# A change to a kernel

A Trainium2 kernel in raw Bass. Each change is traced through the code before it is run; then its result is given, and at the end why.

## The kernel

This version passes the check below. Parts that the changes do not touch are left out, as marked.

~~~python
def build_block(nc, x_in, w_qkv, w_proj, b_proj, w_router, corr_bias, gate_w, up_w, down_w,
                sh_gate_w, sh_up_w, sh_down_w, cond, w_mod, out):
    import concourse.bass as bass
    from concourse import mybir
    from contextlib import ExitStack
    f32, i32, u32, bf16 = mybir.dt.float32, mybir.dt.int32, mybir.dt.uint32, mybir.dt.bfloat16
    ALU, ACT, AX = mybir.AluOpType, mybir.ActivationFunctionType, mybir.AxisListType
    P = 128
    B, N, C = x_in.shape
    T = B * N
    NT = T // P
    TB = NT // B
    GT = 4
    NG = TB // GT
    W = GT * P
    KC = C // P
    HD = 32
    NH = C // HD
    HH = NH // KC
    VE = HD + 1
    E, _, M = gate_w.shape
    M2 = 2 * M
    KD = M // 2
    SM = sh_gate_w.shape[1]
    SC = [(a, min(P, SM - a)) for a in range(0, SM, P)]
    TOPK, G, TOPG = 6, 8, 4
    EG = E // G
    NBLK = (T * TOPK - E) // P + E + 1
    NBLK += -NBLK % 4
    NCOL = E * NT + 1
    EMPTY = NCOL - 1
    LN_EPS, DIV_EPS, GUARD = 1e-5, 1e-15, 0.25
    LOW = -3.0e38
    x_v = x_in.rearrange("b (i p) c -> p (b i) c", p=P)
    out_v = out.rearrange("b (i p) c -> p (b i) c", p=P)
    ctx = ExitStack()
    with ctx:
        def sb(name, shape, dt=f32):
            return ctx.enter_context(nc.sbuf_tensor(name, shape, dt))
        def sem(name):
            return ctx.enter_context(nc.semaphore(name))
        def shared_part(region, width):
            at = [0]
            def take(n):
                a = at[0]
                at[0] += n
                assert at[0] <= width, (at[0], width)
                return region[:, a:a + n]
            return take
        h2_dram = nc.dram_tensor("h2_rows", (T, C), f32).ap()
        lists = nc.dram_tensor("pair_lists", (P * NCOL, 4), f32).ap()
        pair_rows = nc.dram_tensor("pair_rows", (T * TOPK, C), f32).ap()
# ... lines 53 to 55 left out
        EARLY = 24
# ... lines 57 to 60 left out
        X = sb("X", [P, NT, C])
# ... lines 62 to 77 left out
        iota_e = sb("iota_e", [P, E])
# ... lines 79 to 87 left out
        mapf = sb("mapf", [P, 4])
        iota_n = sb("iota_n", [P, NT])
        part = shared_part(down, 2 * E * C)
# ... lines 91 to 108 left out
        part = shared_part(gate_up[:, EARLY * KC * M2:], (E - EARLY) * KC * M2)
# ... lines 110 to 131 left out
        top_i = tmp[:, at:at + TB * 8].bitcast(u32).rearrange("p (i k) -> p i k", i=TB)
        at += TB * 8
        assert at <= KC * 6 * C
        part = shared_part(tok_buf, NT * C // 2)
        R = 4
        xg = part(R * C).rearrange("p (s c) -> p s c", s=R)
        xT = part(2 * C).rearrange("p (s k n) -> p s k n", s=2, k=KC)
        aT = part(2 * 2 * P).rearrange("p (s m n) -> p s m n", s=2, m=2)
        part = shared_part(tok_buf[:, NT * C // 2:], NT * C // 2)
        yw = part(R * C).rearrange("p (s c) -> p s c", s=R)
        act_g = part(2 * M).rearrange("p (s m) -> p s m", s=2)
        act = part(2 * M).rearrange("p (s m) -> p s m", s=2)
        map_i = part(2 * P)[0:1, :].bitcast(i32)
        more = yw.rearrange("p s c -> p (s c)")[:, 0:E * NT].rearrange("p (e n) -> p e n", e=E)
        seg = yw.rearrange("p s c -> p (s c)")[:, E * NT:(NT + 4) * E].rearrange("p (a e) -> p a e", a=4)
        tok_i = sb("tok_i", [P, R], i32)
        dest_i = sb("dest_i", [P, R], i32)
        pair_w = sb("pair_w", [P, R])
        part = shared_part(gate_up, E * KC * M2)
        ring = [part(TOPK * C).rearrange("p (k c) -> p k c", k=TOPK) for _ in range(4)]
        sums = [part(3 * C).rearrange("p (k c) -> p k c", k=3) for _ in range(2)]
        prod = [part(C) for _ in range(2)]
        banks = [ctx.enter_context(nc.psum_tensor(f"bank{i}", [P, 512], f32)) for i in range(8)]
        filled = [sem(f"bank{i}_filled") for i in range(8)]
        drained = [sem(f"bank{i}_drained") for i in range(8)]
# ... lines 157 to 159 left out
        consts = sem("constants_ready")
        pool_passed = sem("pool_passed_waits")
        dve_own, pool_own = sem("dve_own_steps"), sem("pool_own_steps")
        var_ready, rstd_ready, xn_ready, xb_ready = (sem(n) for n in ("var_ready", "rstd_ready", "xn_ready", "xb_ready"))
# ... lines 164 to 169 left out
        mapf_ready = sem("map_columns_ready")
        tok_listed, dest_listed = sem("block_tokens_ready"), sem("block_dests_ready")
        gathered = [sem(f"gathered{s}") for s in range(R)]
        scattered = [sem(f"scattered{s}") for s in range(R)]
        x_turned, xT_copied, gu_done, silu_done, act_done, act_turned, aT_copied, y_done, y_scaled = (
            sem(n) for n in ("x_turned", "xT_copied", "gate_up_done", "silu_done", "act_done", "act_turned", "aT_copied", "y_done", "y_scaled"))
# ... lines 176 to 179 left out
        def plan(key, bank):
            uses[bank] += 1
            use[key] = bank, uses[bank]
# ... lines 183 to 191 left out
        def plan_keys_values(b):
            for g in range(NG):
                for k in range(KC):
                    plan(("hT", b, g, k), k)
                for k in range(KC):
                    plan(("q", b, g, k), 2 + k)
                for i in range(GT):
                    plan(("kv", b, g * GT + i), 4 + i % 2)
            for k in range(KC):
                plan(("vk", b, k), 6 + k)
        def plan_attend(b):
            for g in range(NG):
                for k in range(KC):
                    plan(("num", b, g, k), 2)
                    plan(("den", b, g, k), 3)
                for i in range(GT):
                    plan(("proj", b, g * GT + i), 4 + i % 2)
        def plan_turn(b):
            for g in range(NG):
                for k in range(KC):
                    plan(("h2T", b, g, k), k)
            plan(("router", b), 2)
        def plan_ranks(b):
            plan(("ranks", b), 3)
        def plan_shared(b):
            for g in range(NG):
                for m in range(len(SC)):
                    plan(("sg", b, g, m), 2 * (m % 2))
                    plan(("su", b, g, m), 2 * (m % 2) + 1)
                for i in range(GT):
                    plan(("sd", b, g * GT + i), 4 + i % 2)
# ... lines 223 to 233 left out
        def of(key):
            return banks[use[key][0]]
        def fill(pe, key):
            bank, n = use[key]
            if n > 1:
                pe.wait_ge(drained[bank], n - 1)
            return banks[bank]
        def await_result(eng, key):
            bank, n = use[key]
            eng.wait_ge(filled[bank], n)
            return banks[bank]
        def full(key):
            return filled[use[key][0]]
        def free(key):
            return drained[use[key][0]]
        def await_computed(eng, key):
            eng.wait_ge(full(key), use[key][1])
        def await_read(eng, key):
            eng.wait_ge(free(key), use[key][1])
        def wait(eng, s, value):
            if not isinstance(value, int) or value > 0:
                eng.wait_ge(s, value)
        def blocks(eng, step):
            for i in range(R):
                step(i, 0, i)
            with eng.Fori(1, NBLK // R - 1) as turn:
                for c in range(R):
                    step(c, turn, c)
            for c in range(R):
                step(c, NBLK // R - 1, NBLK - R + c)
        block = ctx.enter_context(nc.Block())
        @block.sync
        def _(sp):
            sp.dma_start(c_row, cond).then_inc(ld_c, 16)
            sp.dma_start(wmod_sb, w_mod.rearrange("(k p) n -> p k n", p=P)).then_inc(ld_mod, 16)
            sp.dma_start(X[:, 0:GT, :], x_v[:, 0:GT, :]).then_inc(ld_x[0], 16)
            sp.dma_start(wqkv_raw, w_qkv.rearrange("(o p) c -> p o c", p=P)).then_inc(ld_qkv, 16)
            sp.dma_start(wproj_raw, w_proj.rearrange("(o p) c -> p o c", p=P)).then_inc(ld_proj, 16)
            sp.dma_start(bga[:, 0, :], b_proj.partition_broadcast(P)).then_inc(ld_proj, 16)
            for g in range(1, NT // GT):
                sp.dma_start(X[:, g * GT:(g + 1) * GT, :], x_v[:, g * GT:(g + 1) * GT, :]).then_inc(ld_x[g], 16)
            sp.dma_start(router[:, :, :], w_router.rearrange("(k p) e -> p k e", p=P)).then_inc(ld_route, 16)
            sp.dma_start(bias_bc[:, :], corr_bias.partition_broadcast(P)).then_inc(ld_route, 16)
            for a, w in enumerate((sh_gate_w, sh_up_w)):
                sp.dma_start(sh_gu[:, a, :, :], w.rearrange("(k p) m -> p k m", p=P)).then_inc(ld_sh, 16)
            for m, (a, n) in enumerate(SC):
                sp.dma_start(sh_dn[0:n, m, :], sh_down_w[a:a + n, :]).then_inc(ld_sh, 16)
            sp.wait_ge(consts, 7)
            sp.dma_start(lists_v, lists_sb[:, :]).then_inc(lists_clear, 16)
            def load_gate_up(e0, e1, s):
                for a, w in enumerate((gate_w, up_w)):
                    for k in range(KC):
                        sp.dma_start(gu_v[:, e0:e1, k, a * M:(a + 1) * M],
                                     w[e0:e1, k * P:(k + 1) * P, :].rearrange("e p m -> p e m")).then_inc(s, 16)
            for e in range(0, EARLY, 8):
                load_gate_up(e, e + 8, ld_early)
            for b in range(B):
                for g in range(NG):
                    sp.wait_ge(h2_ready, b * TB + (g + 1) * GT)
                    t = b * TB + g * GT
                    sp.dma_start(h2_tiles[:, t:t + GT, :], h2[:, g * GT:(g + 1) * GT, :]).then_inc(h2_stored, 16)
            sp.wait_ge(h2_stored, 16 * B * NG)
            await_computed(sp, ("h2T", B - 1, NG - 1, KC - 1))
            sp.wait_ge(recs_ready, B)
            for m in range(2):
                sp.dma_start(dn_v[0:KD, m, :].rearrange("p (e c) -> p e c", e=E),
                             down_w[:, m * KD:(m + 1) * KD, :].rearrange("e p c -> p e c")).then_inc(ld_late, 16)
            load_gate_up(EARLY, E, ld_late)
            sp.wait_ge(listed, 16 * NT * TOPK)
            sp.wait_ge(mapf_ready, 1)
            sp.dma_start(lists_sb[:, :], lists_v).then_inc(ld_lists, 16)
            for s in range(R):
                sp.wait_ge(scattered[s], 16 * NBLK // R)
            for t in range(NT):
                if t >= 4:
                    sp.wait_ge(summed, t - 3)
                sp.dma_start(ring[t % 4].rearrange("p k c -> p (k c)"), pairs_v[:, t, :]).then_inc(fetched[t % 4], 16)
                if t % 4 == 3 and t > 4:
                    sp.wait_ge(out_ready, t - 3)
                    sp.dma_start(out_v[:, t - 7:t - 3, :], X[:, t - 7:t - 3, :]).then_inc(stored, 16)
            sp.wait_ge(out_ready, NT)
            sp.dma_start(out_v[:, NT - 4:NT, :], X[:, NT - 4:NT, :]).then_inc(stored, 16)
            sp.wait_ge(stored, 16 * NT // 4)
        @block.gpsimd
        def _(pool):
            done = [0]
            def link(ins):
                done[0] += 1
                ins.then_inc(pool_own, 1)
                pool.wait_ge(pool_own, done[0])
            link(nc.gpsimd.memset(ident[:, :], 0.0))
            nc.gpsimd.affine_select(out=ident[:, :], in_=ident[:, :], compare_op=ALU.not_equal, fill=1.0,
# ... lines 326 to 330 left out
            nc.gpsimd.iota(iota_e[:, :], [[1, E]], base=0, channel_multiplier=0,
                           allow_small_or_imprecise_dtypes=True).then_inc(consts, 1)
            nc.gpsimd.iota(iota_p[:, :], [[1, 1]], base=0, channel_multiplier=1,
                           allow_small_or_imprecise_dtypes=True).then_inc(consts, 1)
            nc.gpsimd.memset(vv[:, :, :, HD:VE], 1.0).then_inc(consts, 1)
            link(nc.gpsimd.memset(lists_sb[:, :], 0.0))
            nc.gpsimd.iota(lists_sb[:, :].rearrange("p (n w) -> p n w", w=4)[:, :, 1:2], [[0, NCOL]],
                           base=T * TOPK, channel_multiplier=1,
                           allow_small_or_imprecise_dtypes=True).then_inc(consts, 1)
            link(nc.gpsimd.memset(recs[:, :, :, :], 0.0))
            nc.gpsimd.iota(recs[:, :, :, 0], [[P, NT], [0, TOPK]], base=0, channel_multiplier=1,
                           allow_small_or_imprecise_dtypes=True)
            nc.gpsimd.iota(recs[:, :, :, 1], [[P * TOPK, NT], [1, TOPK]], base=0, channel_multiplier=TOPK,
                           allow_small_or_imprecise_dtypes=True).then_inc(consts, 1)
            nc.gpsimd.memset(used[:, :], 0.0)
            nc.gpsimd.iota(iota_n[:, :], [[P, NT]], base=0, channel_multiplier=0,
                           allow_small_or_imprecise_dtypes=True).then_inc(consts, 1)
            nc.gpsimd.memset(nd, 0.0).then_inc(consts, 1)
            def power(out_ap, var_ap, n):
                link(nc.gpsimd.tensor_scalar(out_ap, var_ap, LN_EPS, None, ALU.add))
                return nc.gpsimd.tensor_tensor(out_ap, out_ap, half[:, 0:n], ALU.pow)
            pool.wait_ge(consts, 10)
            for g in range(NT // GT):
                a, z = g * GT, (g + 1) * GT
                pool.wait_ge(var_ready, z)
                power(rstd[:, a:z], mv[:, a:z, 1], GT).then_inc(rstd_ready, 1)
            pool.wait_ge(wpT_ready, 1)
            for t in range(NT):
                pool.wait_ge(xn_ready, t + 1)
                nc.gpsimd.tensor_tensor(X[:, t, :], X[:, t, :], bga[:, t // TB, :], ALU.add).then_inc(xb_ready, 1)
            def second_norm(b):
                for g in range(NG):
                    a = b * TB + g * GT
                    pool.wait_ge(var2_ready, a + GT)
                    power(rstd2[:, a:a + GT], mv2[:, a:a + GT, 1], GT).then_inc(rstd2_ready, 1)
                    for i in range(g * GT, (g + 1) * GT):
                        pool.wait_ge(xn2_ready, b * TB + i + 1)
                        link(nc.gpsimd.tensor_tensor(h2[:, i, :], h2[:, i, :], rows[:, b, 2, :], ALU.mult))
                        nc.gpsimd.tensor_tensor(h2[:, i, :], h2[:, i, :], rows[:, b, 1, :], ALU.add).then_inc(h2_ready, 1)
            def list_pairs(a, z):
                pool.wait_ge(recs_ready, a // TB + 1)
                if a == 0:
                    pool.wait_ge(lists_clear, 16)
                for t in range(a, z):
                    for k in range(TOPK):
                        nc.gpsimd.indirect_dma_start(
                            out=lists, out_offset=bass.IndirectOffsetOnAxis(ap=rows_i[:, t, k:k + 1], axis=0),
                            in_=recs[:, t, k, :], in_offset=None).then_inc(listed, 16)
            second_norm(0)
            list_pairs(0, TB // 2)
            second_norm(1)
            list_pairs(TB // 2, TB)
            list_pairs(TB, NT)
            pool.wait_ge(h2_stored, 16 * B * NG)
            await_computed(pool, ("sd", 0, TB - 1))
            def gather(s, turn):
                wait(pool, tok_listed, R * turn + s + 1)
                if not isinstance(turn, int) or turn > 0:
                    pool.wait_ge(x_turned, R * (turn - 1) + s + 1)
                pool.sem_inc(pool_passed, 1)
                nc.gpsimd.indirect_dma_start(
                    out=xg[:, s, :], out_offset=None, in_=h2_dram,
                    in_offset=bass.IndirectOffsetOnAxis(ap=tok_i[:, s:s + 1], axis=0)).then_inc(gathered[s], 16)
            for s in range(R):
                gather(s, 0)
            def step(c, turn, i):
                if not isinstance(turn, int) or turn < NBLK // R - 1:
                    gather(c, turn + 1)
                pool.wait_ge(y_scaled, R * turn + c + 1)
                pool.sem_inc(pool_passed, 1)
                nc.gpsimd.indirect_dma_start(
                    out=pair_rows, out_offset=bass.IndirectOffsetOnAxis(ap=dest_i[:, c:c + 1], axis=0),
                    in_=yw[:, c, :], in_offset=None, bounds_check=T * TOPK - 1,
                    oob_is_err=False).then_inc(scattered[c], 16)
            blocks(pool, step)
            for t in range(NT):
                pool.wait_ge(summed, t + 1)
                link(nc.gpsimd.tensor_tensor(prod[t % 2], sums[t % 2][:, 0, :], gb[:, t // TB, :], ALU.mult))
                nc.gpsimd.tensor_tensor(X[:, t, :], X[:, t, :], prod[t % 2], ALU.add).then_inc(out_ready, 1)
        @block.scalar
        def _(act_e):
            ps = await_result(act_e, ("c",))
            nc.scalar.activation(csT, ps[:, 0:KC * B].rearrange("p (k b) -> p k b", k=KC),
                                 ACT.Silu).then_inc(free(("c",)), 1)
            def keys_values(b):
                for g in range(NG):
                    n = b * NG + g
                    for k in range(KC):
                        ps = await_result(act_e, ("hT", b, g, k))
                        if n == 0 and k == 0:
                            await_read(act_e, ("modT",))
                        nc.scalar.activation(hT[:, k, :], ps[:, :], ACT.Identity, bias=modT[:, k, b:b + 1],
                                             scale=modT[:, KC + k, b:b + 1]).then_inc(free(("hT", b, g, k)), 1)
                    if b >= 1 and g == 0:
                        await_computed(act_e, ("den", b - 1, NG - 1, KC - 1))
                    for k in range(KC):
                        ps = await_result(act_e, ("q", b, g, k))
                        nc.scalar.activation(qT[:, k, g * W:(g + 1) * W], ps[:, :], ACT.Relu).then_inc(free(("q", b, g, k)), 1)
                    for i in range(GT):
                        t = b * TB + g * GT + i
                        key = ("kv", b, g * GT + i)
                        ps = await_result(act_e, key)
                        if t >= 2:
                            if (t - 2) % TB == TB - 1:
                                await_computed(act_e, ("vk", (t - 2) // TB, KC - 1))
                            else:
                                act_e.wait_ge(kv_used, t - 1 - (t - 2) // TB)
                        if t == 0:
                            act_e.wait_ge(consts, 10)
                        nc.scalar.activation(kk[:, t % 2, :], ps[:, 0:C], ACT.Relu)
                        nc.scalar.activation(vv[:, t % 2, :, 0:HD], ps[:, C:2 * C].rearrange("p (h e) -> p h e", h=NH),
                                             ACT.Copy).then_inc(free(key), 1)
            def turned(b):
                for g in range(NG):
                    for k in range(KC):
                        key = ("h2T", b, g, k)
                        ps = await_result(act_e, key)
                        nc.scalar.activation(h2T[:, b, k, g * W:(g + 1) * W], ps[:, :], ACT.Copy).then_inc(free(key), 1)
                key = ("router", b)
                ps = await_result(act_e, key)
                if b == 1:
                    act_e.wait_ge(recs_ready, 1)
                nc.scalar.activation(score, ps[:, 0:TB * E].rearrange("p (i e) -> p i e", i=TB),
                                     ACT.Sigmoid).then_inc(free(key), 1)
            def shared(b):
                for g in range(NG):
                    for m, (a, n) in enumerate(SC):
                        key = ("sg", b, g, m)
                        ps = await_result(act_e, key)
                        if (b, g) != (0, 0) and m == 0:
                            await_computed(act_e, ("sd", b, g * GT - 1) if g else ("sd", b - 1, TB - 1))
                        if (b, g, m) == (0, 0, 0):
                            act_e.wait_ge(lists_clear, 16)
                        nc.scalar.activation(sT[0:n, m, :], ps[0:n, :], ACT.Silu).then_inc(free(key), 1)
            keys_values(0)
            turned(0)
            keys_values(1)
            turned(1)
            shared(0)
            shared(1)
            def silu(c, n):
                act_e.wait_ge(gu_done, n + 1)
                if not isinstance(n, int) or n >= 2:
                    act_e.wait_ge(act_done, n - 1)
                nc.scalar.activation(act_g[:, c % 2, :], banks[1 + c % 2][:, 0:M], ACT.Silu).then_inc(silu_done, 1)
            silu(0, 0)
            def step(c, turn, i):
                n = R * turn + c
                last = isinstance(n, int) and n == NBLK - 1
                act_e.wait_ge(act_turned, n + 1)
                if not isinstance(n, int) or n >= 2:
                    act_e.wait_ge(y_done, n - 1)
                nc.scalar.activation(aT[0:KD, c % 2, :, :], banks[3][0:KD, 0:2 * P].rearrange("p (m n) -> p m n", m=2),
                                     ACT.Copy).then_inc(aT_copied, 1)
                if not last:
                    silu(c + 1, n + 1)
                act_e.wait_ge(y_done, n + 1)
                act_e.wait_ge(dest_listed, n + 1)
                if not isinstance(turn, int) or turn > 0:
                    act_e.wait_ge(scattered[c], 16 * turn)
                nc.scalar.activation(yw[:, c, :], banks[4 + c % 2][:, 0:C], ACT.Copy,
                                     scale=pair_w[:, c:c + 1]).then_inc(y_scaled, 1)
            blocks(act_e, step)
        @block.vector
        def _(dve):
            done = [0]
            def link(ins):
                done[0] += 1
                ins.then_inc(dve_own, 1)
                dve.wait_ge(dve_own, done[0])
            def link_free(ins, key):
                ins.then_inc(free(key), 1)
                await_read(dve, key)
            V = nc.vector
            await_read(dve, ("c",))
            V.tensor_copy(csB, csT.unsqueeze(3).broadcast_to([P, KC, B, P])).then_inc(cs_ready, 1)
            def first_norm(g):
                dve.wait_ge(ld_x[g], 16)
                for t in range(g * GT, (g + 1) * GT):
                    link(V.bn_stats(stats[:, t, :], X[:, t, :]))
                    V.bn_aggr(mv[:, t, :], stats[:, t, :]).then_inc(var_ready, 1)
            def normalise(g):
                dve.wait_ge(rstd_ready, g + 1)
                dve.wait_ge(var_ready, (g + 1) * GT)
                for t in range(g * GT, (g + 1) * GT):
                    V.tensor_scalar(xn[:, t, :], X[:, t, :], mv[:, t, 0:1], rstd[:, t:t + 1],
                                    ALU.subtract, ALU.mult).then_inc(xn_ready, 1)
            first_norm(0)
            for b in range(B):
                for s in range(2):
# ... lines 521 to 527 left out
                    link(V.tensor_scalar(gate, src, 0.0, 2.0, ALU.is_ge, ALU.mult))
                    V.tensor_scalar(rows[:, b, 1 + s, :], other, float(s), None, ALU.add).then_inc(free(key), 1)
                    link(V.scalar_tensor_tensor(out=gate, in0=gate, scalar=-1.0, in1=rows[:, b, 3, :],
                                                op0=ALU.add, op1=ALU.mult))
            ps = await_result(dve, ("modT",))
            link(V.tensor_copy(modT[:, 0:KC, :], ps[:, 0:KC * B].rearrange("p (k b) -> p k b", k=KC)))
            V.tensor_scalar(modT[:, KC:2 * KC, :], ps[:, KC * B:2 * KC * B].rearrange("p (k b) -> p k b", k=KC),
                            1.0, None, ALU.add).then_inc(free(("modT",)), 1)
            normalise(0)
            for g in range(2 * KC):
                key = ("wT", g)
                ps = await_result(dve, key)
                n = 3 * C // 2
                V.tensor_copy(wT[:, g // 2, (g % 2) * n:(g % 2 + 1) * n], ps[:, 0:n]).then_inc(free(key), 1)
            for g in range(1, NT // GT):
                first_norm(g)
            for k in range(KC):
                key = ("wpT", k)
                ps = await_result(dve, key)
                for b in range(B):
                    last = V.tensor_tensor(wpT[:, b, k, :], ps[:, 0:C], rows[:, b, 0, :], ALU.mult)
                last.then_inc(free(key), 1)
            dve.wait_ge(ld_proj, 32)
            link(V.tensor_tensor(bga[:, 1, :], bga[:, 0, :], rows[:, 1, 0, :], ALU.mult))
            V.tensor_tensor(bga[:, 0, :], bga[:, 0, :], rows[:, 0, 0, :], ALU.mult).then_inc(wpT_ready, 1)
            for g in range(1, NT // GT):
                normalise(g)
            def attend(b):
                for k in range(KC):
# ... lines 557 to 563 left out
                    for h in range(HH):
                        r = slice(h * HD, (h + 1) * HD)
                        V.tensor_copy(nd[r, k, 0, r], ps[r, h * VE:h * VE + HD])
                        last = V.tensor_copy(nd[r, k, 1, r], ps[r, h * VE + HD:(h + 1) * VE].broadcast_to([HD, HD]))
                    last.then_inc(free(key), 1)
                for g in range(NG):
                    for k in range(KC):
# ... lines 571 to 588 left out
                    for i in range(g * GT, (g + 1) * GT):
                        t = b * TB + i
                        V.tensor_scalar(h2[:, i, :], X[:, t, :], mv2[:, t, 0:1], rstd2[:, t:t + 1],
                                        ALU.subtract, ALU.mult).then_inc(xn2_ready, 1)
            def over(ap, shape, axis):
                return ap.unsqueeze(axis).broadcast_to(shape)
            def choose(b):
                shape = [P, TB, E]
                key = ("router", b)
                await_read(dve, key)
                if b == 0:
                    dve.wait_ge(ld_route, 32)
# ... lines 601 to 612 left out
                link(V.tensor_tensor(g_flat, g_flat, flat[1], ALU.max))
                def largest(values, n, width):
                    for i in range(TB):
                        last = V.max(top[:, i, :], values[:, i, :])
# ... lines 617 to 643 left out
            def place(b):
# ... lines 645 to 662 left out
                link(V.tensor_reduce(top_f[:, :, 0:TOPK], weighed, AX.X, ALU.add))
                V.tensor_copy(rows_i[:, b * TB:(b + 1) * TB, :], top_f[:, :, 0:TOPK]).then_inc(recs_ready, 1)
            def shared(b):
                for g in range(NG):
                    for m, (a, n) in enumerate(SC):
                        key = ("su", b, g, m)
                        ps = await_result(dve, key)
                        await_read(dve, ("sg", b, g, m))
                        V.tensor_tensor(sT[0:n, m, :], sT[0:n, m, :], ps[0:n, :], ALU.mult).then_inc(free(key), 1)
                    for i in range(g * GT, (g + 1) * GT):
                        t = b * TB + i
# ... lines 674 to 689 left out
            link(V.memset(seg[:, 2, :], 1.0))
            link(V.tensor_tensor_scan(seg[:, 1, :], seg[:, 2, :], seg[:, 0, :], 0.0, ALU.mult, ALU.add))
            link(V.tensor_tensor(seg[:, 0, :], seg[:, 1, :], seg[:, 0, :], ALU.subtract))
            link(V.tensor_scalar(seg[:, 2, :], seg[:, 1, :], iota_p[:, 0:1], None, ALU.is_le))
            link(V.tensor_reduce(mapf[:, 0:1], seg[:, 2, :], AX.X, ALU.add))
            link(V.tensor_scalar(mapf[:, 0:1], mapf[:, 0:1], float(E - 1), None, ALU.min))
            link(V.tensor_scalar(seg[:, 3, :], iota_e[:, :], mapf[:, 0:1], None, ALU.is_equal))
            link(V.scalar_tensor_tensor(out=seg[:, 0, :], in0=iota_e[:, :], scalar=float(NT), in1=seg[:, 0, :],
                                        op0=ALU.mult, op1=ALU.subtract))
            link(V.tensor_tensor(seg[:, 3, :], seg[:, 3, :], seg[:, 0, :], ALU.mult))
            link(V.tensor_reduce(mapf[:, 1:2], seg[:, 3, :], AX.X, ALU.add))
            link(V.tensor_tensor(mapf[:, 1:2], mapf[:, 1:2], iota_p[:, 0:1], ALU.add))
            link(V.tensor_tensor(mapf[:, 2:3], iota_p[:, 0:1], seg[:, 1, E - 1:E], ALU.is_ge))
            link(V.scalar_tensor_tensor(out=mapf[:, 1:2], in0=mapf[:, 2:3], scalar=2.0 * P * NT, in1=mapf[:, 1:2],
                                        op0=ALU.mult, op1=ALU.add))
            V.tensor_scalar(mapf[:, 1:2], mapf[:, 1:2], float(EMPTY), None, ALU.min).then_inc(mapf_ready, 1)
            ps = await_result(dve, ("map",))
            V.tensor_copy(map_i[0:1, :], ps[0:1, 0:2 * P]).then_inc(free(("map",)), 1)
            await_read(dve, ("map",))
            dve.wait_ge(ld_lists, 16)
            def list_column(n):
                return dve.value_load(map_i[0:1, bass.ds(P + n, 1)], min_val=0, max_val=EMPTY)
            def tokens(c, n, turn):
                col = list_column(n)
                if not isinstance(turn, int) or turn > 0:
                    dve.wait_ge(gathered[c], 16 * turn)
                V.tensor_copy(tok_i[:, c:c + 1], lists_sb[:, bass.ds(col * 4, 1)]).then_inc(tok_listed, 1)
            def dests(c, n, turn):
                col = list_column(n)
                if not isinstance(turn, int) or turn > 0:
                    dve.wait_ge(scattered[c], 16 * turn)
                V.tensor_copy(dest_i[:, c:c + 1], lists_sb[:, bass.ds(col * 4 + 1, 1)])
                V.tensor_copy(pair_w[:, c:c + 1], lists_sb[:, bass.ds(col * 4 + 2, 1)]).then_inc(dest_listed, 1)
            def copy_x(c, n):
                dve.wait_ge(x_turned, n + 1)
                if not isinstance(n, int) or n >= 2:
                    dve.wait_ge(gu_done, n - 1)
                V.tensor_copy(xT[:, c % 2], banks[0][:, 0:C].rearrange("p (k n) -> p k n", k=KC)).then_inc(xT_copied, 1)
            def multiply(c, n):
                dve.wait_ge(silu_done, n + 1)
                if not isinstance(n, int) or n >= 2:
                    dve.wait_ge(act_turned, n - 1)
                V.tensor_tensor(act[:, c % 2, :], act_g[:, c % 2, :], banks[1 + c % 2][:, M:M2], ALU.mult).then_inc(act_done, 1)
            for n in range(R):
                tokens(n, n, 0)
            dests(0, 0, 0)
            copy_x(0, 0)
            copy_x(1, 1)
            multiply(0, 0)
            def step(c, turn, i):
                n = R * turn + c
                static = isinstance(n, int)
                if not static or n + R < NBLK:
                    tokens(c, n + R, turn + 1)
                if not static or n + 1 < NBLK:
                    dests((c + 1) % R, n + 1, turn + (c + 1) // R)
                if not static or n + 2 < NBLK:
                    copy_x(c, n + 2)
                if not static or n + 1 < NBLK:
                    multiply(c + 1, n + 1)
            blocks(dve, step)
            for t in range(NT):
                dve.wait_ge(fetched[t % 4], 16 * (t // 4 + 1))
                if t >= 2:
                    dve.wait_ge(out_ready, t - 1)
                r, s = ring[t % 4], sums[t % 2]
                link(V.tensor_tensor(s, r[:, 0:3, :], r[:, 3:6, :], ALU.add))
                link(V.tensor_tensor(s[:, 0, :], s[:, 0, :], s[:, 1, :], ALU.add))
                V.tensor_tensor(s[:, 0, :], s[:, 0, :], s[:, 2, :], ALU.add).then_inc(summed, 1)
        @block.tensor
        def _(pe):
            mm = nc.tensor.matmul
            def turn(out_ap, in_ap):
                return nc.tensor.transpose(out_ap, in_ap, ident[:, :])
            pe.wait_ge(consts, 10)
            pe.wait_ge(ld_c, 16)
# ... lines 766 to 796 left out
            def drained_by(key):
                await_read(pe, key)
            def keys_values(b):
                pend = []
# ... lines 801 to 888 left out
            def ranks(b):
                pe.wait_ge(sel_ready, b + 1)
                ps = fill(pe, ("ranks", b))
                w = TB * E
                moving = sel_bf.rearrange("p i e -> p (i e)")
                mm(ps[:, 0:w], tri[:, :], moving, start=True, stop=True)
                mm(ps[:, w:2 * w], ones_bf[:, :], moving, start=True, stop=True).then_inc(full(("ranks", b)), 1)
            def shared(b):
                if b == 0:
# ... lines 898 to 925 left out
            shared(1)
            pe.wait_ge(mapf_ready, 1)
            ps = fill(pe, ("map",))
            for a in range(2):
                last = mm(ps[0:1, a * P:(a + 1) * P], mapf[:, a:a + 1], ident[:, :], start=True, stop=True)
            last.then_inc(full(("map",)), 1)
            for bank in range(8):
                pe.wait_ge(drained[bank], uses[bank])
            pe.wait_ge(ld_early, 16 * EARLY // 8 * 2 * KC)
            pe.wait_ge(ld_late, 16 * (2 + 2 * KC))
            def turn_x(s, n, turn):
                pe.wait_ge(gathered[s], 16 * (turn + 1))
                if not isinstance(n, int) or n >= 1:
                    pe.wait_ge(xT_copied, n)
                for k in range(KC):
                    last = nc.tensor.transpose(banks[0][:, k * P:(k + 1) * P], xg[:, s, k * P:(k + 1) * P], ident[:, :])
                last.then_inc(x_turned, 1)
            def gate_and_up(c, n):
                e = pe.value_load(map_i[0:1, bass.ds(n, 1)], min_val=0, max_val=E - 1)
                pe.wait_ge(xT_copied, n + 1)
                if not isinstance(n, int) or n >= 2:
                    pe.wait_ge(act_done, n - 1)
                for k in range(KC):
                    last = mm(banks[1 + c % 2][:, 0:M2], xT[:, c % 2, k, :],
                              gate_up[:, bass.ds(e * (KC * M2) + k * M2, M2)], start=k == 0, stop=k == KC - 1)
                last.then_inc(gu_done, 1)
            def turn_act(c, n):
                pe.wait_ge(act_done, n + 1)
                if not isinstance(n, int) or n >= 1:
                    pe.wait_ge(aT_copied, n)
                for m in range(2):
                    last = nc.tensor.transpose(banks[3][0:KD, m * P:(m + 1) * P], act[:, c % 2, m * KD:(m + 1) * KD], ident[:, :])
                last.then_inc(act_turned, 1)
            def down_rows(c, n):
                e = pe.value_load(map_i[0:1, bass.ds(n, 1)], min_val=0, max_val=E - 1)
                pe.wait_ge(aT_copied, n + 1)
                if not isinstance(n, int) or n >= 2:
                    pe.wait_ge(y_scaled, n - 1)
                for m in range(2):
                    last = mm(banks[4 + c % 2][:, 0:C], aT[0:KD, c % 2, m, :],
                              down[0:KD, bass.ds(e * C + m * E * C, C)], start=m == 0, stop=m == 1)
                last.then_inc(y_done, 1)
            turn_x(0, 0, 0)
            turn_x(1, 1, 0)
            gate_and_up(0, 0)
            def step(c, turn, i):
                n = R * turn + c
                static = isinstance(n, int)
                turn_act(c, n)
                if not static or n + 2 < NBLK:
                    turn_x((c + 2) % R, n + 2, turn + (c + 2) // R)
                if not static or n + 1 < NBLK:
                    gate_and_up(c + 1, n + 1)
                down_rows(c, n)
            blocks(pe, step)
_INS = ['L0_attn_x', 'L0_attn_w_qkv', 'L0_attn_w_proj', 'L0_attn_b_proj', 'L0_ffn_w_router', 'L0_ffn_corr_bias',
        'L0_ffn_gate_w', 'L0_ffn_up_w', 'L0_ffn_down_w', 'L0_ffn_sh_gate_w', 'L0_ffn_sh_up_w', 'L0_ffn_sh_down_w',
        'L0_c', 'L0_wmod']
def kernel(**inputs):
    import numpy as _np
    import concourse.bacc as _bacc
    from concourse import mybir as _mybir
    from concourse.bass_utils import run_bass_kernel_spmd as _run
    nc = _bacc.Bacc("TRN2", target_bir_lowering=False, num_devices=1)
    arrays, args = {}, []
    for name in _INS:
        a = _np.ascontiguousarray(inputs[name])
        arrays[f"in_{name}"] = a
        args.append(nc.dram_tensor(f"in_{name}", a.shape, _mybir.dt.from_np(a.dtype), kind="ExternalInput").ap())
    shape = inputs["L0_attn_x"].shape
    args.append(nc.dram_tensor("out_0", shape, _mybir.dt.float32, kind="ExternalOutput").ap())
# ... lines 997 to 1000 left out
~~~

## The check

Each version is built for the chip and then run in the instruction-level simulator with its race detector on. The run must end, and the outputs must be finite and agree with the reference within bounds. A version can fail by a data race, a semaphore race, a deadlock, NaN or inf, wrong values, a read of memory that it has not written, or a refusal by the build. The simulator fills memory that was never written with NaN and refuses most reads of bytes that still belong to an earlier tile.

## Change 1, to the kernel above

~~~diff
--- before.py
+++ after.py
@@ -26,7 +26,9 @@
     TOPK, G, TOPG = 6, 8, 4
     EG = E // G
     NBLK = (T * TOPK - E) // P + E + 1
-    NBLK += -NBLK % 4
+    TURNS = -(-NBLK // 4)
+    FEWEST = T * TOPK // P // 4 - 1
+    MAP_W = P + 8
     NCOL = E * NT + 1
     EMPTY = NCOL - 1
     LN_EPS, DIV_EPS, GUARD = 1e-5, 1e-15, 0.25
@@ -141,7 +143,7 @@
         yw = part(R * C).rearrange("p (s c) -> p s c", s=R)
         act_g = part(2 * M).rearrange("p (s m) -> p s m", s=2)
         act = part(2 * M).rearrange("p (s m) -> p s m", s=2)
-        map_i = part(2 * P)[0:1, :].bitcast(i32)
+        map_i = part(2 * MAP_W + 1)[0:1, :].bitcast(i32)
         more = yw.rearrange("p s c -> p (s c)")[:, 0:E * NT].rearrange("p (e n) -> p e n", e=E)
         seg = yw.rearrange("p s c -> p (s c)")[:, E * NT:(NT + 4) * E].rearrange("p (a e) -> p a e", a=4)
         tok_i = sb("tok_i", [P, R], i32)
@@ -253,14 +255,20 @@
         def wait(eng, s, value):
             if not isinstance(value, int) or value > 0:
                 eng.wait_ge(s, value)
+        def load_last_turn(eng):
+            return 1 + eng.value_load(map_i[0:1, 2 * MAP_W:2 * MAP_W + 1], min_val=FEWEST - 1, max_val=TURNS - 2)
+        def load_values(eng, which, section, turn):
+            _, values = nc.values_load_multi_w_load_instructions(
+                map_i[0:1, bass.ds(section * MAP_W + R * turn, 2 * R)], engines=(which,),
+                skip_runtime_bounds_check_because="the map's entries are clamped where they are made")
+            return values
         def blocks(eng, step):
-            for i in range(R):
-                step(i, 0, i)
-            with eng.Fori(1, NBLK // R - 1) as turn:
-                for c in range(R):
-                    step(c, turn, c)
-            for c in range(R):
-                step(c, NBLK // R - 1, NBLK - R + c)
+            last_turn = load_last_turn(eng)
+            step(0, False)
+            with eng.Fori(1, TURNS - 1) as turn:
+                with eng.If(turn < last_turn):
+                    step(turn, False)
+            step(last_turn, True)
         block = ctx.enter_context(nc.Block())
         @block.sync
         def _(sp):
@@ -302,8 +310,10 @@
             sp.wait_ge(listed, 16 * NT * TOPK)
             sp.wait_ge(mapf_ready, 1)
             sp.dma_start(lists_sb[:, :], lists_v).then_inc(ld_lists, 16)
+            await_read(sp, ("map",))
+            last_turn = load_last_turn(sp)
             for s in range(R):
-                sp.wait_ge(scattered[s], 16 * NBLK // R)
+                sp.wait_ge(scattered[s], 16 * last_turn + 16)
             for t in range(NT):
                 if t >= 4:
                     sp.wait_ge(summed, t - 3)
@@ -383,25 +393,31 @@
             list_pairs(TB, NT)
             pool.wait_ge(h2_stored, 16 * B * NG)
             await_computed(pool, ("sd", 0, TB - 1))
-            def gather(s, turn):
-                wait(pool, tok_listed, R * turn + s + 1)
-                if not isinstance(turn, int) or turn > 0:
-                    pool.wait_ge(x_turned, R * (turn - 1) + s + 1)
-                pool.sem_inc(pool_passed, 1)
+            await_read(pool, ("map",))
+            def fetch(s):
                 nc.gpsimd.indirect_dma_start(
                     out=xg[:, s, :], out_offset=None, in_=h2_dram,
                     in_offset=bass.IndirectOffsetOnAxis(ap=tok_i[:, s:s + 1], axis=0)).then_inc(gathered[s], 16)
             for s in range(R):
-                gather(s, 0)
-            def step(c, turn, i):
-                if not isinstance(turn, int) or turn < NBLK // R - 1:
-                    gather(c, turn + 1)
+                pool.wait_ge(tok_listed, s + 1)
+                fetch(s)
+            def gather_next(c, turn):
+                pool.wait_ge(tok_listed, R * turn + R + c + 1)
+                pool.wait_ge(x_turned, R * turn + c + 1)
+                pool.sem_inc(pool_passed, 1)
+                fetch(c)
+            def scatter(c, turn):
                 pool.wait_ge(y_scaled, R * turn + c + 1)
                 pool.sem_inc(pool_passed, 1)
                 nc.gpsimd.indirect_dma_start(
                     out=pair_rows, out_offset=bass.IndirectOffsetOnAxis(ap=dest_i[:, c:c + 1], axis=0),
                     in_=yw[:, c, :], in_offset=None, bounds_check=T * TOPK - 1,
                     oob_is_err=False).then_inc(scattered[c], 16)
+            def step(turn, last):
+                for c in range(R):
+                    if not last:
+                        gather_next(c, turn)
+                    scatter(c, turn)
             blocks(pool, step)
             for t in range(NT):
                 pool.wait_ge(summed, t + 1)
@@ -473,10 +489,13 @@
                 if not isinstance(n, int) or n >= 2:
                     act_e.wait_ge(act_done, n - 1)
                 nc.scalar.activation(act_g[:, c % 2, :], banks[1 + c % 2][:, 0:M], ACT.Silu).then_inc(silu_done, 1)
+            await_read(act_e, ("map",))
             silu(0, 0)
-            def step(c, turn, i):
+            def step(turn, last):
+                for c in range(R):
+                    block_step(c, turn, last and c == R - 1)
+            def block_step(c, turn, last):
                 n = R * turn + c
-                last = isinstance(n, int) and n == NBLK - 1
                 act_e.wait_ge(act_turned, n + 1)
                 if not isinstance(n, int) or n >= 2:
                     act_e.wait_ge(y_done, n - 1)
@@ -702,20 +721,24 @@
             link(V.tensor_tensor(mapf[:, 2:3], iota_p[:, 0:1], seg[:, 1, E - 1:E], ALU.is_ge))
             link(V.scalar_tensor_tensor(out=mapf[:, 1:2], in0=mapf[:, 2:3], scalar=2.0 * P * NT, in1=mapf[:, 1:2],
                                         op0=ALU.mult, op1=ALU.add))
-            V.tensor_scalar(mapf[:, 1:2], mapf[:, 1:2], float(EMPTY), None, ALU.min).then_inc(mapf_ready, 1)
+            link(V.tensor_scalar(mapf[:, 1:2], mapf[:, 1:2], float(EMPTY), None, ALU.min))
+            link(V.tensor_scalar(seg[:, 3, 0:TURNS], iota_e[:, 0:TURNS], float(R), None, ALU.mult))
+            link(V.tensor_scalar(seg[:, 3, 0:TURNS], seg[:, 3, 0:TURNS], seg[:, 1, E - 1:E], None, ALU.is_lt))
+            link(V.tensor_reduce(mapf[:, 2:3], seg[:, 3, 0:TURNS], AX.X, ALU.add))
+            link(V.memset(map_i, 0))
+            V.tensor_scalar(mapf[:, 2:3], mapf[:, 2:3], -2.0, None, ALU.add).then_inc(mapf_ready, 1)
+            dve.wait_ge(mapf_ready, 1)
+            link(V.tensor_copy(map_i[0:1, 2 * MAP_W:2 * MAP_W + 1], mapf[0:1, 2:3]))
             ps = await_result(dve, ("map",))
-            V.tensor_copy(map_i[0:1, :], ps[0:1, 0:2 * P]).then_inc(free(("map",)), 1)
+            V.tensor_copy(map_i[0:1, 0:2 * MAP_W].rearrange("p (a n) -> p a n", a=2)[:, :, 0:P],
+                          ps[0:1, 0:2 * P].rearrange("p (a n) -> p a n", a=2)).then_inc(free(("map",)), 1)
             await_read(dve, ("map",))
             dve.wait_ge(ld_lists, 16)
-            def list_column(n):
-                return dve.value_load(map_i[0:1, bass.ds(P + n, 1)], min_val=0, max_val=EMPTY)
-            def tokens(c, n, turn):
-                col = list_column(n)
+            def tokens(c, col, turn):
                 if not isinstance(turn, int) or turn > 0:
                     dve.wait_ge(gathered[c], 16 * turn)
                 V.tensor_copy(tok_i[:, c:c + 1], lists_sb[:, bass.ds(col * 4, 1)]).then_inc(tok_listed, 1)
-            def dests(c, n, turn):
-                col = list_column(n)
+            def dests(c, col, turn):
                 if not isinstance(turn, int) or turn > 0:
                     dve.wait_ge(scattered[c], 16 * turn)
                 V.tensor_copy(dest_i[:, c:c + 1], lists_sb[:, bass.ds(col * 4 + 1, 1)])
@@ -730,23 +753,26 @@
                 if not isinstance(n, int) or n >= 2:
                     dve.wait_ge(act_turned, n - 1)
                 V.tensor_tensor(act[:, c % 2, :], act_g[:, c % 2, :], banks[1 + c % 2][:, M:M2], ALU.mult).then_inc(act_done, 1)
-            for n in range(R):
-                tokens(n, n, 0)
-            dests(0, 0, 0)
+            DVE = mybir.EngineType.DVE
+            cols = load_values(dve, DVE, 1, 0)
+            for c in range(R):
+                tokens(c, cols[c], 0)
+            dests(0, cols[0], 0)
             copy_x(0, 0)
             copy_x(1, 1)
             multiply(0, 0)
-            def step(c, turn, i):
-                n = R * turn + c
-                static = isinstance(n, int)
-                if not static or n + R < NBLK:
-                    tokens(c, n + R, turn + 1)
-                if not static or n + 1 < NBLK:
-                    dests((c + 1) % R, n + 1, turn + (c + 1) // R)
-                if not static or n + 2 < NBLK:
-                    copy_x(c, n + 2)
-                if not static or n + 1 < NBLK:
-                    multiply(c + 1, n + 1)
+            def step(turn, last):
+                cols = load_values(dve, DVE, 1, turn)
+                for c in range(R):
+                    n = R * turn + c
+                    if not last:
+                        tokens(c, cols[c + R], turn + 1)
+                    if not last or c + 1 < R:
+                        dests((c + 1) % R, cols[c + 1], turn + (c + 1) // R)
+                    if not last or c + 2 < R:
+                        copy_x(c, n + 2)
+                    if not last or c + 1 < R:
+                        multiply(c + 1, n + 1)
             blocks(dve, step)
             for t in range(NT):
                 dve.wait_ge(fetched[t % 4], 16 * (t // 4 + 1))
@@ -940,8 +966,7 @@
                 for k in range(KC):
                     last = nc.tensor.transpose(banks[0][:, k * P:(k + 1) * P], xg[:, s, k * P:(k + 1) * P], ident[:, :])
                 last.then_inc(x_turned, 1)
-            def gate_and_up(c, n):
-                e = pe.value_load(map_i[0:1, bass.ds(n, 1)], min_val=0, max_val=E - 1)
+            def gate_and_up(c, n, e):
                 pe.wait_ge(xT_copied, n + 1)
                 if not isinstance(n, int) or n >= 2:
                     pe.wait_ge(act_done, n - 1)
@@ -956,8 +981,7 @@
                 for m in range(2):
                     last = nc.tensor.transpose(banks[3][0:KD, m * P:(m + 1) * P], act[:, c % 2, m * KD:(m + 1) * KD], ident[:, :])
                 last.then_inc(act_turned, 1)
-            def down_rows(c, n):
-                e = pe.value_load(map_i[0:1, bass.ds(n, 1)], min_val=0, max_val=E - 1)
+            def down_rows(c, n, e):
                 pe.wait_ge(aT_copied, n + 1)
                 if not isinstance(n, int) or n >= 2:
                     pe.wait_ge(y_scaled, n - 1)
@@ -967,16 +991,18 @@
                 last.then_inc(y_done, 1)
             turn_x(0, 0, 0)
             turn_x(1, 1, 0)
-            gate_and_up(0, 0)
-            def step(c, turn, i):
-                n = R * turn + c
-                static = isinstance(n, int)
-                turn_act(c, n)
-                if not static or n + 2 < NBLK:
-                    turn_x((c + 2) % R, n + 2, turn + (c + 2) // R)
-                if not static or n + 1 < NBLK:
-                    gate_and_up(c + 1, n + 1)
-                down_rows(c, n)
+            PE = mybir.EngineType.PE
+            gate_and_up(0, 0, load_values(pe, PE, 0, 0)[0])
+            def step(turn, last):
+                experts = load_values(pe, PE, 0, turn)
+                for c in range(R):
+                    n = R * turn + c
+                    turn_act(c, n)
+                    if not last or c + 2 < R:
+                        turn_x((c + 2) % R, n + 2, turn + (c + 2) // R)
+                    if not last or c + 1 < R:
+                        gate_and_up(c + 1, n + 1, experts[c + 1])
+                    down_rows(c, n, experts[c])
             blocks(pe, step)
 _INS = ['L0_attn_x', 'L0_attn_w_qkv', 'L0_attn_w_proj', 'L0_attn_b_proj', 'L0_ffn_w_router', 'L0_ffn_corr_bias',
         'L0_ffn_gate_w', 'L0_ffn_up_w', 'L0_ffn_down_w', 'L0_ffn_sh_gate_w', 'L0_ffn_sh_up_w', 'L0_ffn_sh_down_w',
~~~

### Trace

1. Diff in order.
   - Constants: `NBLK` is no longer rounded. New `TURNS`, `FEWEST`, `MAP_W`.
   - `map_i` grows from `2 * P` to `2 * MAP_W + 1` words in the second half of `tok_buf`.
   - New `load_last_turn` and `load_values`; `blocks` gains a run-time last turn with `If`.
   - sync: `await_read` of `("map",)`, a load, and a register wait on `scattered[s]`.
   - gpsimd: `gather` becomes `fetch` and `gather_next`, and `scatter` is taken out of `step`.
   - scalar: `await_read` of the map, and `last` passed in.
   - vector: turn count in `mapf[:, 2:3]`, memset of `map_i`, count stored, padded map copy, grouped column loads.
   - tensor: grouped expert loads.

2. Sizes. `2 * C` columns of a bank for `kv`, and banks `k`, `2 + k`, `6 + k` for two `k`, point to C = 256, KC = 2. `shared(0)`, `shared(1)` give B = 2. `xg`, `xT` and `aT` need 1024 + 512 + 512 = 2048 words, so NT*C/2 >= 2048 and NT = 16. `ranks` writes 2*TB*E <= 512 columns, so with EARLY = 24 and loads of eight, E = 32. Then T = 2048. NBLK = 12256 // 128 + 33 = 95 + 33 = 128, TURNS = 32, FEWEST = 96 // 4 - 1 = 23, MAP_W = 136. The old rounding added 0.

3. Does `map_i` still fit its part? Width is 2048 words. `yw` takes 1024, `act_g` and `act` take 4M, and `map_i` takes 273 instead of 256. The assert holds if 4M <= 751, so M <= 187; the old code allowed M <= 192. M comes from `gate_w`, whose shape is not printed. The split into two halves of `KD = M // 2` hints at M above 128. M = 160 gives 1024 + 640 + 273 = 1937 and fits; M = 192 gives 2065 and would trip the assert. This stays open: no printed line fixes M.

4. Is the memset of `map_i` too early for an older tenant of `tok_buf`? Before it, DVE has gone through `shared(1)`, where it awaits every `su` result, and `sg` comes before it on the same banks pattern. The Trainium skill's TensorE page states that matmuls complete in program order, so PE reads behind those results are over. `seg` was already written in the same half at this time. The older aliases (lines 91 to 131) and lines 674 to 689 are left out, so only this much is shown.

5. Turn count. `seg[:, 1, E - 1:E]` is the inclusive sum of blocks, on all partitions. The new lines put 4t in `seg[:, 3, 0:32]`, compare `is_lt` with the total, and add. The total 96 gives 24 trues (t = 0..23); 97 gives 25; 127 gives 32. Count minus 2 is stored, and `load_last_turn` adds 1, so last_turn = count - 1. Range of the stored value: total is at least 12288/128 = 96, so at least 22 = FEWEST - 1; at most 30 = TURNS - 2. `iota_e[:, 0:TURNS]` needs 32 columns and E is 32. The bounds agree exactly.

6. Same-engine order. Each added op but the add of -2.0 is in `link`, which increments `dve_own` and waits. That add increments `mapf_ready`, followed by `dve.wait_ge(mapf_ready, 1)`. The copy into word 272 is linked after the linked memset. The skill's VectorE page says a DRAIN does not make a read-after-write safe; these waits do. PE reads `mapf[:, 0:2]` only, after `mapf_ready`, and column 1 was linked earlier.

7. Who sees word 272? It is complete before DVE issues the map copy that increments `free(("map",))`. sync, gpsimd and scalar each wait with `await_read`; DVE does too; PE waits `drained[bank] >= uses[bank]` for all banks. Every load follows its wait. SP's wait sits after the `ld_lists` DMA is issued, and the map needs only `mapf_ready` and PE, so there is no cycle.

8. Map layout. The output view is two rows of 136, first 128 of each; the source is two rows of 128. Loads take 8 words: turn 0 reads 0..7, turn 15 reads 60..67, turn 31 reads 124..131 < 136. Words 128..135 are zero from the memset, so nothing unwritten is read. Section 1 ends at 136 + 131 = 267 < 272.

9. Turns, with count = 26, last_turn = 25. `step(0, False)`; `Fori(1, 31)` runs turns 1..30 and `If(turn < last_turn)` lets 1..24 run; then `step(25, True)`. All engines load the same word. With last_turn = 31, turns 1..30 run and then 31, as before.

10. Pool. Four `fetch` calls wait on tok_listed 1..4. Turn 0, c = 0: `gather_next` waits tok_listed >= 5 and x_turned >= 1, the old values for turn + 1. Last turn: scatter only. The dropped `pool_passed` increments have no printed consumer. Each `scattered[c]` ends at 16 * (last_turn + 1), which SP awaits exactly: for 25, 416. `gathered` also ends at that value.

11. DVE. Prologue gives tokens 0..3, dests 0, copy_x 0 and 1, multiply 0. Turn 0 gives tokens 4..7, dests 1..4 from `cols[1..4]`, copy_x 2..5, multiply 1..4. In the last turn dests and multiply stop at c = 2 and copy_x at c = 1, matching PE's `turn_x` guard `c + 2 < R` and `gate_and_up` guard `c + 1 < R`. Reuse of `tok_i[c]` waits `gathered[c]` >= 16 * (turn + 1); `dest_i` waits `scattered[c]`.

12. Scalar. `last and c == R - 1` skips only the final silu. Waits y_done n - 1, act_done n - 1 and scattered 16 * turn are unchanged. All producers count 4 * (last_turn + 1) blocks, so no wait exceeds its supply.

13. PE. `experts[c + 1]` for c = 3 is index 4, block 4(turn + 1), the right expert. Section 0 was clamped at E - 1. Are skipped blocks needed? Blocks past the total hold EMPTY columns only, whose scatters are out of bounds and dropped, so no pair row is lost.

14. `load_values` gives no value range to `bass.ds(col * 4, 1)`. Whether the builder accepts that, and whether eight registers fit beside the loop registers, is not shown; the Trainium skill does not say.

15. Weighing. No race, hang or wrong value follows from the printed lines. The remaining dangers are at the build: the 17 added words of `map_i` if M is 192, and the grouped loads. The riskiest new access is the read of word 272 by four other engines; `await_read(..., ("map",))` behind the linked copy closes it. The forecast is a pass, with a build refusal as the main alternative.

Verdict before the run: it passes the check (chance of passing: 71 in 100).

### Result

The version passed the check.

## Why change 1 passed

A near version failed with a data race:

~~~text
RaceCondition: Single-core race (core 0)
READ(mapf) without proper synchronization with prior op WRITE(mapf) which is DVE instruction #424, but this READ is only synchronized with DVE instructions through #423.
Prior Instruction I-1956 : DVE TensorScalarPtr wait:S[dve_own_steps]>=190 out=[dt.float32@mapf_set+2:[[4, 128], [1, 1]]] in=[dt.float32@mapf_set+2:[[4, 128], [1, 1]], -1] op0=AluOpType.add reverse0=False op1=AluOpType.bypass reverse1=False apply_transpose=False is_tensor_scalar_addr=False is_scalar_tensor_tensor=False is_tensor_tensor_scan=False negate_second_output=False  update:S[map_columns_ready]++1
[cut]
~~~

From that version to this one:

~~~diff
--- before.py
+++ after.py
@@ -256,4 +256,6 @@
             if not isinstance(value, int) or value > 0:
                 eng.wait_ge(s, value)
+        def load_last_turn(eng):
+            return 1 + eng.value_load(map_i[0:1, 2 * MAP_W:2 * MAP_W + 1], min_val=FEWEST - 1, max_val=TURNS - 2)
         def load_values(eng, which, section, turn):
             _, values = nc.values_load_multi_w_load_instructions(
@@ -262,5 +264,5 @@
             return values
         def blocks(eng, step):
-            last_turn = eng.value_load(map_i[0:1, 2 * MAP_W:2 * MAP_W + 1], min_val=FEWEST, max_val=TURNS - 1)
+            last_turn = load_last_turn(eng)
             step(0, False)
             with eng.Fori(1, TURNS - 1) as turn:
@@ -268,5 +270,4 @@
                     step(turn, False)
             step(last_turn, True)
-            return last_turn
         block = ctx.enter_context(nc.Block())
         @block.sync
@@ -311,5 +312,5 @@
             sp.dma_start(lists_sb[:, :], lists_v).then_inc(ld_lists, 16)
             await_read(sp, ("map",))
-            last_turn = sp.value_load(map_i[0:1, 2 * MAP_W:2 * MAP_W + 1], min_val=FEWEST, max_val=TURNS - 1)
+            last_turn = load_last_turn(sp)
             for s in range(R):
                 sp.wait_ge(scattered[s], 16 * last_turn + 16)
@@ -726,5 +727,6 @@
             link(V.tensor_reduce(mapf[:, 2:3], seg[:, 3, 0:TURNS], AX.X, ALU.add))
             link(V.memset(map_i, 0))
-            V.tensor_scalar(mapf[:, 2:3], mapf[:, 2:3], -1.0, None, ALU.add).then_inc(mapf_ready, 1)
+            V.tensor_scalar(mapf[:, 2:3], mapf[:, 2:3], -2.0, None, ALU.add).then_inc(mapf_ready, 1)
+            dve.wait_ge(mapf_ready, 1)
             link(V.tensor_copy(map_i[0:1, 2 * MAP_W:2 * MAP_W + 1], mapf[0:1, 2:3]))
             ps = await_result(dve, ("map",))
~~~

The weakest place is the turn count on DVE. `V.tensor_scalar(mapf[:, 2:3], ..., -2.0, ...)` writes column 2 outside `link`, and increments only `mapf_ready`. The next DVE instruction, `link(V.tensor_copy(map_i[0:1, 2 * MAP_W:2 * MAP_W + 1], mapf[0:1, 2:3]))`, reads it. `dve.wait_ge(mapf_ready, 1)` between them orders the read.

The near version has the same write and read without that wait. Its message names the writer by its add of -1, its output `mapf_set+2` and its update of `map_columns_ready`. The reader's line is cut; it is likely that copy, since it is the next DVE read of `mapf`. "Only synchronized with DVE instructions through #423" fits: the last `link` covered the instruction before the write.

The rule is in the message and in the Trainium skill's VectorE page: the DRAIN does not make a same-engine read-after-write safe. The other differing lines move a 1 from the stored value into `load_last_turn`; they do not order this pair.

Beyond that, the linked copy and then the map's `free` increment publish word 272 to the other engines, and every engine derives the same `last_turn`.

On a chip. No chip run of this version is shown, and a pass in the simulator leaves that open.

The trace in hindsight. The forecast was right. Step 6 decided it: it quotes `dve.wait_ge(mapf_ready, 1)` and applies the read-after-write rule. Step 15 ranks the cross-engine read of word 272 as riskiest, although the near version most likely broke on the DVE copy that fills that word. Recounting gives NBLK 128, stored counts 22 to 30, map words up to 267, `scattered` 416 and 17 added words. The pass settles two open doubts: the `map_i` part fits, so M is at most 187 (step 3), and the builder accepts the grouped loads (step 14). Step 4 and the meaning of the block total in step 5 rested partly on left-out lines.

To carry over. When a change adds a Vector instruction that reads what the preceding Vector instruction wrote, check that between the two Vector itself has a wait that covers the writer, or an explicit drain. An increment meant for other engines orders nothing on Vector until Vector waits for it, or for an increment that another engine makes after waiting for it.
